# A change to a kernel

A Trainium2 kernel in raw Bass. Each change is traced through the code before it is run; then its result is given, and at the end why.

## The inputs

From the reference program:

~~~python
kernel_name = 'mk_decoder_preln_d4_seqx_r4_181b19'
~~~

The reference program's inputs, by name, type and shape:

~~~text
x: float32 [2, 512, 256]
ctx_1024: float32 [2, 1024, 256]
fside_BxSxS2_0: float32 [2, 512, 1024]
mask_BxS2_if1: int32 [2, 1024]
mask_BxSxS2_ik1: int32 [2, 512, 1024]
L0_attn_ln1_w: float32 [256]
L0_attn_ln1_b: float32 [256]
L0_attn_conv_w: float32 [256, 1, 4]
L0_attn_conv_b: float32 [256]
L0_attn_qk_w: float32 [256, 256]
L0_attn_v_w: float32 [256, 256]
L0_attn_g_w: float32 [256, 256]
L0_attn_g_b: float32 [256]
L0_attn_o_w: float32 [256, 256]
L0_attn_onorm_w: float32 [256]
L0_attn_onorm_b: float32 [256]
L0_attn_gamma_attn: float32 [16, 1, 1]
L0_attn_ln2_w: float32 [256]
L0_attn_ln2_b: float32 [256]
L0_attn_gate_w: float32 [1024, 256]
L0_attn_up_w: float32 [1024, 256]
L0_attn_down_w: float32 [256, 1024]
L0_attn_gamma1: float32 [256]
L0_attn_gamma2: float32 [256]
L0_ffn_A: float32 [6, 100, 16]
L0_ffn_B: float32 [6, 16, 256]
L0_ffn_w_gate: float32 [256, 6]
L0_ffn_wt_w: float32 [256, 256]
L0_ffn_wt_b: float32 [256]
L0_ffn_wd_w: float32 [256, 256]
L0_ffn_wd_b: float32 [256]
L0_ffn_scale: float32 [1]
L1_attn_time_mix_k: float32 [256]
L1_attn_time_mix_v: float32 [256]
L1_attn_time_mix_r: float32 [256]
L1_attn_W_k: float32 [256, 256]
L1_attn_W_v: float32 [256, 256]
L1_attn_W_r: float32 [256, 256]
L1_attn_W_o: float32 [256, 256]
L1_attn_time_decay: float32 [256]
L1_attn_time_first: float32 [256]
L1_xattn_W0: float32 [256, 256]
L1_xattn_W1: float32 [256, 256]
L1_ffn_w1: float32 [1024, 256]
L1_ffn_b1: float32 [1024]
L1_ffn_w2: float32 [256, 1024]
L1_ffn_b2: float32 [256]
L2_attn_w_qkv: float32 [3072, 256]
L2_attn_w_proj: float32 [256, 1024]
L2_attn_b_proj: float32 [256]
L2_xattn_wq_k: float32 [256, 256]
L2_xattn_wq_b: float32 [256]
L2_xattn_wk_k: float32 [256, 256]
L2_xattn_wk_b: float32 [256]
L2_xattn_wv_k: float32 [256, 256]
L2_xattn_wv_b: float32 [256]
L2_xattn_wo_k: float32 [256, 256]
L2_xattn_wo_b: float32 [256]
L2_ffn_Win: float32 [256, 64]
L2_ffn_bin_: float32 [64]
L2_ffn_W1: float32 [64, 16]
L2_ffn_b1: float32 [64, 16]
L2_ffn_W2: float32 [64, 16]
L2_ffn_b2: float32 [64]
L2_ffn_Wout: float32 [64, 256]
L2_ffn_bout: float32 [256]
L3_attn_W_attn: float32 [256, 768]
L3_attn_b_attn: float32 [768]
L3_attn_W_proj: float32 [256, 256]
L3_attn_b_proj: float32 [256]
L3_attn_temperature: float32 [1]
L3_xattn_Wq: float32 [1024, 256]
L3_xattn_bq: float32 [1024]
L3_xattn_Wk: float32 [1024, 256]
L3_xattn_bk: float32 [1024]
L3_xattn_Wv: float32 [1024, 256]
L3_xattn_bv: float32 [1024]
L3_xattn_Wo: float32 [256, 1024]
L3_xattn_bo: float32 [256]
L3_ffn_W1: float32 [1024, 256]
L3_ffn_b1: float32 [1024]
L3_ffn_W2: float32 [256, 1024]
L3_ffn_b2: float32 [256]
~~~

## The kernel

This version passes the check below. Parts that the changes do not touch are left out, as marked.

~~~python
from contextlib import ExitStack, contextmanager
import numpy as np
from concourse import bass, mybir
from concourse.alu_op_type import AluOpType as OP
ACT = mybir.ActivationFunctionType
AX = mybir.AxisListType
F32 = mybir.dt.float32
BF16 = mybir.dt.bfloat16
I32 = mybir.dt.int32
B, S, D, S2 = 2, 512, 256, 1024
NT = B * S
P = 128
DC = D // P
FF = 1024
FC = FF // P
H = 16
E_, L_, R_ = 6, 100, 16
LN_EPS = 1e-5
BIG = 1e30
FMIN = float(np.finfo(np.float32).min)
ROUND = 12582912.0
FX = 4096.0
FXMAX = 8 * FX - 1
HALF = 0.49998
# ... lines 25 to 28 left out
          "L1_attn_time_first", "L1_ffn_b2", "L2_attn_b_proj", "L2_xattn_wo_b", "L2_ffn_bout",
          "L3_attn_b_proj", "L3_xattn_bo", "L3_ffn_b2"]
VEC1024 = ["L1_ffn_b1", "L2_ffn_b1", "L3_ffn_b1"]
VCOL, _n = {}, 0
for _v in VEC256:
    VCOL[_v] = _n
    _n += 2
for _v in VEC1024:
    VCOL[_v] = _n
    _n += 8
for _v in ("L2_ffn_bin_", "L2_ffn_b2", "L0_ffn_scale", "L3_attn_temperature"):
    VCOL[_v] = _n
    _n += 1
NVEC = _n
MHA = {
    "L2_attn": dict(groups=8, heads=2, rows=64, dh=64, keys=S, causal=False, kind="fixed"),
    "L2_xattn": dict(groups=4, heads=4, rows=32, dh=16, keys=S2, causal=False, kind="grouped"),
    "L3_attn": dict(groups=4, heads=4, rows=32, dh=16, keys=S, causal=True, kind="alibi"),
    "L3_xattn": dict(groups=8, heads=2, rows=64, dh=64, keys=S, causal=True, kind="causal"),
}
class Tok:
    def __init__(self, ch, n, loop):
        self.ch, self.n, self.loop = ch, n, loop
class Chan:
    def __init__(self, nc, ctx, name, step=1):
        self.sem, self.step, self.n, self.name = ctx.enter_context(nc.semaphore(name)), step, 0, name
class Loop:
    def __init__(self, i, trips, start):
        self.i, self.trips, self.start, self.open, self.per = i, trips, start, True, None
class Prog:
    def __init__(self, nc, ctx, aps, counts, seen):
        self.nc, self.ctx, self.a = nc, ctx, aps
        self.pe, self.dve, self.act, self.pool, self.sp = nc.tensor, nc.vector, nc.scalar, nc.gpsimd, nc.sync
        self.c = {n: Chan(nc, ctx, "s_" + n) for n in ("pe", "dve", "act", "pool")}
        self.loop, self.waited = None, {}
        self.counts, self.seen = counts, seen
        self.dma_chans = []
    def mark(self, eng, ins):
        ch = self.c[eng]
        ins.then_inc(ch.sem, 1)
        ch.n += 1
        return Tok(ch, ch.n, self.loop)
    def E(self, ins):
        return self.mark("pe", ins)
    def V(self, ins):
        return self.mark("dve", ins)
    def A(self, ins):
        return self.mark("act", ins)
    def G(self, ins):
        return self.mark("pool", ins)
    def dma_chan(self, name):
        ch = Chan(self.nc, self.ctx, "d_" + name, 16)
        self.dma_chans.append(ch)
        return ch
    def dma(self, ch, out, in_, eng=None):
        (eng or self.sp).dma_start(out, in_).then_inc(ch.sem, 16)
        ch.n += 16
        return Tok(ch, ch.n, self.loop)
    def W(self, eng, *toks):
        flat, todo = {}, list(toks)
        while todo:
            t = todo.pop()
            if isinstance(t, (list, tuple)):
                todo += t
            elif t is not None:
                flat.setdefault(t.ch.name, []).append(t)
        for name, ts in flat.items():
            for t in sorted(ts, key=lambda t: -t.n):
                if t.loop is not None and t.loop.open:
                    value, key = t.n + t.loop.i * self.counts[t.loop.name][name], t.n
                elif t.loop is not None:
                    value = t.n + (t.loop.trips - 1) * t.loop.per[name]
                    key = value
                else:
                    value = key = t.n
                k = (id(eng), name)
                if key <= self.waited.get(k, 0):
                    continue
                self.waited[k] = key
                eng.wait_ge(t.ch.sem, value)
    def now(self, *names):
        return [Tok(self.c[n], self.c[n].n, self.loop) for n in names if self.c[n].n]
    def plain(self, eng, name):
        if self.loop is not None:
            eng.wait_ge(self.c[name].sem, 1)
    def meet(self, *dma):
        toks = self.now("pe", "dve", "act", "pool")
        for eng in (self.pe, self.dve, self.act, self.pool, self.sp):
            self.W(eng, toks, *dma)
    @contextmanager
    def fori(self, name, trips):
        self.meet()
        every = list(self.c.values()) + self.dma_chans
        start = {ch.name: ch.n for ch in every}
        self.counts.setdefault(name, {})
        with self.nc.Fori(0, trips) as i:
            loop = Loop(i, trips, start)
            loop.name = name
            for ch in every:
                self.counts[name].setdefault(ch.name, 0)
            self.loop, self.waited = loop, {}
            for eng in (self.pe, self.dve, self.act, self.pool, self.sp):
                for n in ("pe", "dve", "act", "pool"):
                    ch = self.c[n]
                    if self.counts[name][ch.name]:
                        eng.wait_ge(ch.sem, start[ch.name] + i * self.counts[name][ch.name])
            yield i
            per = {ch.name: ch.n - start[ch.name] for ch in every}
        self.seen[name] = {k: v for k, v in per.items() if v}
        loop.per, loop.open = per, False
        for ch in every:
            ch.n = start[ch.name] + trips * per[ch.name]
        self.loop, self.waited = None, {}
        self.meet()
def view(t, off, *dims):
    n = int(np.prod(dims))
    ap = t[:, off:off + n]
    if len(dims) == 1:
        return ap
    names = "abcd"[:len(dims)]
    pat = "p (" + " ".join(names) + ") -> p " + " ".join(names)
    return ap.rearrange(pat, **{k: v for k, v in zip(names[1:], dims[1:])})
def decoder(nc, a, stages, counts, seen):
    ctx = ExitStack()
    with ctx:
        def sb(name, cols, dt=F32):
            return ctx.enter_context(nc.sbuf_tensor(name, [P, cols], dt))
        g = Prog(nc, ctx, a, counts, seen)
        g.X = view(sb("resid", DC * NT), 0, DC, NT)
        g.Hn = view(sb("normed", DC * NT), 0, DC, NT)
        g.ctxK = view(sb("ctx_keys", 16 * D), 0, 16, D)
        g.ctxT = view(sb("ctx_feat", DC * B * S2), 0, DC, B * S2)
        g.WA = sb("arena_a", 8192)
        g.WB = sb("arena_b", 8192)
        g.work = sb("work", 19 * 1024)
        g.wst = sb("head_weights", 3 * DC * P + P + 8)
        g.vec = sb("vecs", NVEC)
        g.one = sb("mean_matrix", P)
        g.iden = sb("identity", P)
        g.small = sb("small", 256)
        g.ps = ctx.enter_context(nc.psum_tensor("ps", [P, 4096], F32))
        g.ring = [None] * 4
        g.ring_i = 0
        g.d_in = g.dma_chan("in")
        g.d_ctx = g.dma_chan("ctx")
        g.d_w = g.dma_chan("w")
        g.d_w2 = g.dma_chan("w2")
        g.d_st = g.dma_chan("stage")
        g.d_out = g.dma_chan("out")
        g.dma(g.d_in, g.vec[:, :], a["vecs"])
        g.dma(g.d_in, g.iden[:, :], a["ident"])
        t_in = g.dma(g.d_in, g.X, a["xT"].rearrange("(c p) t -> p c t", p=P))
        g.dma(g.d_ctx, g.ctxK, a["ctx_keys"].rearrange("(k p) d -> p k d", p=P), nc.scalar)
        g.t_ctx = g.dma(g.d_ctx, g.ctxT, a["ctxT"].rearrange("(c p) t -> p c t", p=P), nc.scalar)
        g.V(nc.vector.memset(g.one[:, :], 1.0 / D))
        const = sb("constants", 3)
        g.eps, g.ln15, g.e9 = (const[:, j:j + 1] for j in range(3))
        for ap, value in ((g.eps, LN_EPS), (g.ln15, 15 * float(np.log(2.0))), (g.e9, 1e-9)):
            g.V(nc.vector.memset(ap, value))
        g.meet(t_in, g.t_ctx)
        g.resid = [t_in, t_in]
        for s in stages:
            STAGES[s](g)
            g.meet()
            g.ring = [None] * 4
        t_out = g.dma(g.d_out, a["out"].rearrange("(c p) t -> p c t", p=P), g.X)
        g.W(nc.sync, t_out)
def vcol(g, name, c=0):
    return g.vec[:, VCOL[name] + c:VCOL[name] + c + 1]
def slot(g):
    i = g.ring_i
    g.ring_i = (i + 1) % 4
    g.W(g.pe, g.ring[i])
    return i, g.ps[:, i * 1024:(i + 1) * 1024]
def half(n):
    return slice(n * S, (n + 1) * S)
def layernorm(g, src, dst, ready, sq, tmp, w=None, b=None, put=None):
# ... lines 206 to 209 left out
    for n in range(B):
        g.W(g.pe, ready[n])
        for c in range(DC):
            mm = g.pe.matmul(mean[:, half(n)], one, src[:, c, half(n)], start=c == 0, stop=c == DC - 1)
        t1.append(g.E(mm))
    t2 = []
    for n in range(B):
        g.W(g.dve, t1[n], ready[n])
        for c in range(DC):
            t = g.V(g.dve.tensor_tensor(dst[:, c, half(n)], src[:, c, half(n)], mean[:, half(n)], OP.subtract))
        t2.append(t)
    g.ring[im] = t2[-1]
    t3 = []
    for n in range(B):
        g.W(g.act, t2[n])
        t3.append(g.A(g.act.activation(sq[:, :, half(n)], dst[:, :, half(n)], ACT.Square)))
    t4 = []
    for n in range(B):
        g.W(g.pe, t3[n])
        for c in range(DC):
            mm = g.pe.matmul(var[:, half(n)], one, sq[:, c, half(n)], start=c == 0, stop=c == DC - 1)
        t4.append(g.E(mm))
    t6 = []
    for n in range(B):
        g.W(g.act, t4[n])
        t5 = g.A(g.act.activation(tmp[:, half(n)], var[:, half(n)], ACT.Ln, bias=g.eps))
        g.W(g.act, t5)
        t6.append(g.A(g.act.activation(tmp[:, half(n)], tmp[:, half(n)], ACT.Exp, scale=-0.5)))
    g.ring[iv] = t6[-1]
    out = []
    for n in range(B):
        g.W(g.dve, t6[n])
        for c in range(DC):
            last = w is None
            o = put(c, n) if last and put is not None else dst[:, c, half(n)]
            t = g.V(g.dve.tensor_tensor(o, dst[:, c, half(n)], tmp[:, half(n)], OP.mult))
            if not last:
                g.W(g.dve, t)
                o = put(c, n) if put is not None else dst[:, c, half(n)]
                t = g.V(g.dve.tensor_scalar(o, dst[:, c, half(n)], vcol(g, w, c), vcol(g, b, c), OP.mult, OP.add))
        out.append(t)
    return tuple(out)
def project(g, wT, src, kts, mts, evac, ready, src_ap=None):
    out = []
    for m in range(mts):
        i, ps = slot(g)
        for n in range(B):
            g.W(g.pe, ready[n] if isinstance(ready, tuple) else ready)
            for k in range(kts):
                rhs = src_ap(k, n) if src_ap else src[:, k, half(n)]
                mm = g.pe.matmul(ps[:, half(n)], wT[:, k, m * P:(m + 1) * P], rhs, start=k == 0, stop=k == kts - 1)
        t = g.E(mm)
        g.ring[i] = evac(m, ps, t)
        out.append(g.ring[i])
    return out
def add_resid(g, bias=None, scale=None):
    toks = []
    def evac(m, ps, t):
        g.W(g.dve, t)
        if bias is None:
            t = g.V(g.dve.tensor_tensor(g.X[:, m, :], ps, g.X[:, m, :], OP.add))
        else:
            t = g.V(g.dve.scalar_tensor_tensor(out=g.X[:, m, :], in0=ps, scalar=vcol(g, bias, m),
                                               in1=g.X[:, m, :], op0=OP.add, op1=OP.add))
        g.resid = [t, t]
        return t
    return evac
def load(g, ch, dst, src, *after):
    g.W(g.sp, *after)
    return g.dma(ch, dst, src)
def l0_attn(g):
    a = g.a
    A, Bt, w = g.WA, g.WB, g.work
    tw = load(g, g.d_w, A[:, :], a["w_l0_attn"])
    W = {n: view(A, i * 512, 2, 256) for i, n in enumerate(("qk", "v", "g", "o"))}
# ... lines 285 to 289 left out
    K = 1024
# ... lines 291 to 298 left out
    t1 = layernorm(g, g.X, hin, g.resid, sq, tmp)
    z = g.G(g.pool.memset(hpad[:, :, :, 0:3], 0.0))
    t2 = layernorm(g, hin, g.Hn, t1, sq, tmp, "L0_attn_ln1_w", "L0_attn_ln1_b",
                   put=lambda c, n: hpad[:, c, n, 3:])
    g.W(g.dve, z)
    tx = []
    for c in range(DC):
# ... lines 306 to 308 left out
        for j in range(1, 4):
            g.W(g.dve, t)
            t = g.V(g.dve.scalar_tensor_tensor(out=xc[:, c], in0=hpad[:, c, :, j:j + S], scalar=vcol(g, f"cw{j}", c),
                                               in1=xc[:, c], op0=OP.mult, op1=OP.add))
        tx.append(t)
    t = g.V(g.dve.memset(ones, 1.0))
    g.W(g.dve, t)
    td = []
    for c in range(DC):
# ... lines 318 to 321 left out
        g.W(g.dve, t)
        td.append(t)
    t = g.V(g.dve.tensor_scalar(rdec, dec, 1e-6, None, OP.add))
    g.W(g.dve, t)
# ... lines 326 to 328 left out
    def ev_qk(m, ps, t):
        g.W(g.act, t)
        g.A(g.act.activation(kk[:, m, :], ps, ACT.Copy))
        return g.A(g.act.activation(sq[:, m, :], ps, ACT.Square))
    tq = project(g, W["qk"], xcf, DC, DC, ev_qk, tx[-1])
    def ev_v(m, ps, t):
        g.W(g.act, t)
        return g.A(g.act.activation(v[:, m, :], ps, ACT.Copy))
    tv = project(g, W["v"], xcf, DC, DC, ev_v, tx[-1])
    for m in range(DC):
        i, ps = slot(g)
        g.W(g.pe, tq[m])
        for n in range(B):
            mm = g.pe.matmul(ps[:, half(n)], blk, sq[:, m, half(n)], start=True, stop=True)
        t = g.E(mm)
        g.W(g.dve, t)
        t = g.V(g.dve.tensor_scalar(tmp, ps, 1e-24, None, OP.max))
        g.ring[i] = t
        g.W(g.act, t)
        t = g.A(g.act.activation(tmp, tmp, ACT.Ln, scale=2.0 ** 30))
# ... lines 349 to 353 left out
    def ev_g(m, ps, t):
        g.W(g.act, t)
        return g.A(g.act.activation(gate[:, m, :], ps, ACT.Sigmoid, bias=vcol(g, "L0_attn_g_b", m)))
# ... lines 357 to 379 left out
    def ev_o(m, ps, t):
        g.W(g.act, t)
        return g.A(g.act.activation(ao[:, m, :], ps, ACT.Copy))
# ... lines 383 to 392 left out
    sil = [view(w, 15 * K, NT), view(w, 16 * K, NT)]
    ts = [None, None]
    th = None
    for m in range(FC):
        def ev_gate(_, ps, t):
            g.W(g.act, t, ts[m % 2])
            g.tsil = g.A(g.act.activation(sil[m % 2], ps, ACT.Silu))
            return g.tsil
        def ev_up(_, ps, t):
            g.W(g.dve, t, g.tsil)
            ts[m % 2] = g.V(g.dve.tensor_tensor(hid[:, m, :], ps, sil[m % 2], OP.mult))
            return ts[m % 2]
        project(g, Wg[:, :, m * P:(m + 1) * P], h2, DC, 1, ev_gate, tn)
        th = project(g, Wu[:, :, m * P:(m + 1) * P], h2, DC, 1, ev_up, tn)[0]
    def ev_d(m, ps, t):
        g.W(g.dve, t)
        t = g.V(g.dve.scalar_tensor_tensor(out=x2[:, m, :], in0=ps, scalar=vcol(g, "L0_attn_gamma2", m),
                                           in1=x2[:, m, :], op0=OP.mult, op1=OP.add))
        g.W(g.dve, t)
        t2 = g.V(g.dve.tensor_tensor(g.X[:, m, :], g.X[:, m, :], x2[:, m, :], OP.add))
        g.resid = [t2, t2]
        return t
# ... lines 415 to 444 left out
        g.ring[i] = t
        g.resid[b] = t
def l0_ffn(g):
# ... lines 448 to 452 left out
    WT, WD = view(Bt, 3500, 2, D), view(Bt, 4100, 2, D)
# ... lines 454 to 487 left out
    PT = view(w, 3 * K, E_, NT)
# ... lines 489 to 524 left out
        g.ring[i] = te
# ... lines 526 to 576 left out
def l1_attn(g):
# ... lines 578 to 580 left out
    W = {n: view(Bt, i * 512, 2, 256) for i, n in enumerate(("k", "v", "r", "o"))}
# ... lines 582 to 600 left out
    flat = {n: x.rearrange("p c b s -> p c (b s)") for n, x in mixed.items()}
    g.W(g.pe, tw)
    def copy_to(dst, func=ACT.Copy):
        def ev(m, ps, t):
            g.W(g.act, t)
            return g.A(g.act.activation(dst[:, m, :], ps, func))
        return ev
# ... lines 608 to 626 left out
    sp, sn = view(A, 4200, 2, B, S), view(g.WB, 4200 - 100, 2, B, S)
# ... lines 628 to 630 left out
    def clamp_exp(dst, t):
        g.W(g.dve, t)
        t = g.V(g.dve.tensor_scalar(dst, dst, -30.0, None, OP.max))
        g.W(g.act, t)
        return g.A(g.act.activation(dst, dst, ACT.Exp))
    te = []
    for c in range(DC):
        p0, p1 = pb[:, c, :, 0:S], pb[:, c, :, 1:]
        t = g.V(g.dve.scalar_tensor_tensor(out=sp[:, c], in0=p0, scalar=vcol(g, "L1_attn_time_decay", c),
                                           in1=p1, op0=OP.add, op1=OP.subtract))
        t1_ = g.V(g.dve.tensor_tensor(sn[:, c], kb[:, c], p1, OP.subtract))
        te.append(clamp_exp(sp[:, c], t))
        te.append(clamp_exp(sn[:, c], t1_))
        t = g.V(g.dve.tensor_scalar(uk[:, c], kb[:, c], vcol(g, "L1_attn_time_first", c), None, OP.add))
        g.W(g.dve, t)
# ... lines 646 to 648 left out
        t1_ = g.V(g.dve.tensor_tensor(sc[:, c], uk[:, c], mx[:, c], OP.subtract))
        te.append(clamp_exp(so[:, c], t))
        te.append(clamp_exp(sc[:, c], t1_))
    g.W(g.dve, te, tv)
    for c in range(DC):
        t = g.V(g.dve.tensor_tensor(sn[:, c], sn[:, c], vb[:, c], OP.mult))
        g.W(g.dve, t)
        for b in range(B):
            tq = g.V(g.dve.tensor_tensor_scan(qb[:, c, b, 1:], sp[:, c, b], sn[:, c, b], 0.0, OP.mult, OP.add))
        t = g.V(g.dve.tensor_tensor(mx[:, c], so[:, c], sc[:, c], OP.add))
        g.W(g.act, t)
# ... lines 660 to 672 left out
def l1_xattn(g):
# ... lines 674 to 676 left out
    W = [view(Bt, 0, 2, D), view(Bt, 512, 2, D)]
# ... lines 678 to 680 left out
    u = view(w, 3 * K, 2, NT)
    tu = list(layernorm(g, g.X, u, g.resid, sq, tmp))
    g.W(g.dve, tmk)
    tmk = g.V(g.dve.tensor_scalar(madd, mraw, 0.0, FMIN, OP.is_equal, OP.mult))
    key = view(w, 5 * K, 2, NT)
    prob = [view(w, (7 + j) * K, S2) for j in range(4)]
    PT = [view(w, 11 * K, 8, S), view(w, 15 * K, 8, S)]
# ... lines 688 to 691 left out
    for hop in range(2):
        def ev(m, ps, t):
            g.W(g.act, t)
            return g.A(g.act.activation(key[:, m, :], ps, ACT.Copy))
        tk = project(g, W[hop], u, DC, DC, ev, tuple(tu))
        g.W(g.pe, tk)
        for b in range(B):
            for qt in range(4):
# ... lines 700 to 702 left out
                for hf in range(2):
                    for c in range(DC):
                        mm = g.pe.matmul(ps[:, half(hf)], key[:, c, q0:q0 + P],
                                         g.ctxT[:, c, b * S2 + hf * S:b * S2 + (hf + 1) * S], start=c == 0, stop=c == 1)
                t = g.E(mm)
                nm, su, rs = (sm[:, o + j:o + j + 1] for o in (0, 8, 16))
                g.W(g.dve, t, pfree[j])
                t = g.ring[i] = g.V(g.dve.tensor_tensor_reduce(prob[j], ps, madd[:, b, :], -1.0, BIG * 3e8, OP.add,
                                                               OP.min, nm))
                g.W(g.act, t)
# ... lines 713 to 722 left out
                g.W(g.act, t, ptfree[b])
                tpt = g.ring[i] = g.A(g.act.activation(PT[b][:, :, qt * P:(qt + 1) * P],
                                                       ps.rearrange("p (k t) -> p k t", k=8), ACT.Copy))
                n_u += 1
# ... lines 727 to 733 left out
            g.W(g.dve, t)
            t = g.ring[i] = g.V(g.dve.tensor_tensor(u[:, :, half(b)], ps.rearrange("p (c s) -> p c s", c=2),
                                                    u[:, :, half(b)], OP.add))
            tu[b] = t
# ... lines 738 to 740 left out
def quantize(g, src, dst, tmp, sc, ready, engine=None):
    am, s, inv, al = (sc[:, i:i + 1] for i in range(4))
    g.W(g.dve, ready)
    t = g.V(g.dve.tensor_reduce(am, src, AX.X, OP.max, apply_absolute_value=True))
    g.W(g.pool, t)
    t = g.G(g.pool.partition_all_reduce(al, am, P, bass.bass_isa.ReduceOp.max))
    g.W(g.dve, t)
    t = g.V(g.dve.tensor_scalar(s, al, 1e-6, 1.0 / 127, OP.max, OP.mult))
# ... lines 749 to 777 left out
    def ev1(m, ps, t):
        g.W(g.act, t, tb1)
        return g.A(g.act.activation(hid[:, m, :], ps, ACT.Gelu, scale=ss[:, 0:1], bias=b1s[:, m:m + 1]))
# ... lines 781 to 791 left out
    def ev2(m, ps, t):
        g.W(g.dve, t)
        t = g.V(g.dve.tensor_scalar(o[:, m, :], ps, ss[:, 1:2], b2s[:, m:m + 1], OP.mult, OP.add))
        g.W(g.dve, t)
        t2 = g.V(g.dve.tensor_tensor(g.X[:, m, :], g.X[:, m, :], o[:, m, :], OP.add))
        g.resid = [t2, t2]
        return t
    project(g, W2q.rearrange("p (c f) -> p c f", c=FC), hidq.rearrange("p (c t) -> p c t", c=FC), FC, DC, ev2,
            [tq, tw2])
def mha(g, name):
    a, w, K = g.a, g.work, 1024
    cf = MHA[name]
    kind, nh, rows, keys = cf["kind"], cf["heads"], cf["rows"], cf["keys"]
    cross = name.endswith("xattn")
    nk = keys // P
    src = g.ctxT if cross else g.Hn
    kstride = S2 if cross else S
    q = [view(w, h * K, NT) for h in range(nh)]
    kT = view(w, 4 * K, B, keys)
    v = view(w, 6 * K, B, nk, P)
    NP = 3
    prob = [view(w, (8 + j) * K, keys) for j in range(NP)]
    PT = [view(w, (11 + 4 * j) * K, nh, nk, P) for j in range(2)]
# ... lines 815 to 817 left out
    sm = view(g.small, 0, 64)
    fixed = kind == "fixed"
    A, Bt = g.WA, g.WB
    fx = [view(A, o, K) for o in (0, K, 2 * K, 3 * K, 6 * K, 7 * K)] if fixed else None
    oT = view(A, 0, 8, NT) if not fixed and kind != "grouped" else None
    if fixed:
        oT = view(Bt, 0, 8, NT)
        sgn = [view(A, 4096 + j * 512, 512) for j in range(2)]
        nint = [view(A, 5120 + j * 512, 512).bitcast(I32) for j in range(2)]
    if kind == "grouped":
        G = view(A, 0, B, 4, S2)
        NEG = view(Bt, 0, B, 4, S2)
# ... lines 830 to 837 left out
        oT = None
    if kind in ("alibi", "causal"):
        rel = view(Bt, 0, S)
        tr = load(g, g.d_w, rel, a["rel" if kind == "alibi" else "causal"])
        g.W(g.dve, tr)
        g.W(g.pool, tr)
        if kind == "alibi":
            slopes = g.wst[:, 768 + P + 2:768 + P + 2 + nh]
            bias = [view(Bt, (1 + h) * S, S) for h in range(nh)]
    zero = []
    g.meet()
    for h in range(nh):
        zero.append(g.G(g.pool.memset(q[h], 0.0)))
    if kind == "grouped":
        oT = None
    scale = {"fixed": 1.0, "grouped": 0.25, "alibi": 0.25, "causal": 0.125}[kind]
    if kind == "alibi":
        rt = view(g.small, 100, 1)
        t = g.V(g.dve.reciprocal(rt, vcol(g, "L3_attn_temperature")))
        g.W(g.dve, t)
        t = g.V(g.dve.tensor_scalar(rt, rt, 0.25, None, OP.mult))
        g.W(g.dve, t)
        scale = rt
    wsrc = a["w_" + name]
    if kind == "grouped":
        oT = g.ctxK.rearrange("p k d -> p (k d)").rearrange("p (g t) -> p g t", t=NT)
    with g.fori(name, cf["groups"]) as gi:
        g.ring = [None] * 4
        g.ring_i = 0
        tw = g.dma(g.d_st, g.wst[:, 0:768], wsrc[gi])
        tw = g.dma(g.d_st, bqk, a["bqk_" + name][gi])
        tw = g.dma(g.d_st, bv, a["bv_" + name][gi].partition_broadcast(P))
        if kind == "alibi":
            tw = g.dma(g.d_st, slopes, a["slopes"][gi].partition_broadcast(P))
        for e in (g.pe, g.dve, g.act, g.pool):
            g.W(e, tw)
        if kind == "alibi":
            for h in range(nh):
                g.plain(g.pool, "pool")
                tb = g.G(g.pool.tensor_scalar(bias[h], rel, slopes[:, h:h + 1], 1.0, OP.mult, OP.mult))
        def fixed_point(src_ps, t, dst, sc_out, parts, st):
            y, s_ = st
            g.W(g.act, t)
            t = g.A(g.act.activation(y, src_ps, ACT.Copy, scale=FX))
            g.W(g.act, t)
            tf = t
            t1 = g.A(g.act.activation(s_, y, ACT.Sign))
            g.W(g.dve, t1)
            t = g.V(g.dve.tensor_scalar(y, y, FXMAX, -FXMAX, OP.min, OP.max))
            g.W(g.dve, t)
            n_ = s_.bitcast(I32)
            t = g.V(g.dve.scalar_tensor_tensor(out=n_, in0=s_, scalar=-HALF, in1=y, op0=OP.mult, op1=OP.add))
            g.W(g.dve, t)
            for d_, p0, p1 in parts:
                t = g.V(g.dve.tensor_scalar(d_, n_[p0:p1] if p1 - p0 < P else n_, sc_out, None, OP.mult))
            return tf, t
        i, ps = slot(g)
        for n in range(B):
            for c in range(DC):
                mm = g.pe.matmul(ps[:, half(n)], ws[0][:, c, :], g.Hn[:, c, half(n)], start=c == 0, stop=c == 1)
        t = g.E(mm)
        if fixed:
            parts = [(q[h][h * rows:(h + 1) * rows, :], h * rows, (h + 1) * rows) for h in range(nh)]
            g.ring[i], tq = fixed_point(ps, t, None, 0.125, parts, (fx[0], fx[1]))
        else:
            g.W(g.dve, t)
            for h in range(nh):
                r0 = h * rows
                tq = g.V(g.dve.tensor_scalar(q[h][r0:r0 + rows, :], ps[r0:r0 + rows, :], bqk[r0:r0 + rows, 0:1],
                                             scale if isinstance(scale, float) else scale[r0:r0 + rows, :],
                                             OP.add, OP.mult))
            g.ring[i] = tq
        kf = kT.rearrange("p b k -> p (b k)")
        for b2 in range(max(1, keys * B // NT)):
            i, ps = slot(g)
            for n in range(2):
                k0 = b2 * NT + n * S if keys == S2 else n * kstride
                for c in range(DC):
                    mm = g.pe.matmul(ps[:, half(n)], ws[1][:, c, :], src[:, c, k0:k0 + S], start=c == 0, stop=c == 1)
            t = g.E(mm)
            if fixed:
                g.ring[i], tk = fixed_point(ps, t, None, 1.0 / FX, [(kf, 0, P)], (fx[2], fx[3]))
            else:
                g.W(g.act, t)
                tk = g.ring[i] = g.A(g.act.activation(kf[:, b2 * NT:b2 * NT + NT], ps, ACT.Identity, bias=bqk[:, 1:2]))
        for b2 in range(B * nk // 8):
            i, ps = slot(g)
# ... lines 925 to 932 left out
            if fixed:
                g.ring[i], tv = fixed_point(ps, t, None, 1.0 / FX, [(vf.rearrange("p k d -> p (k d)"), 0, P)],
                                            (fx[4], fx[5]))
            else:
                g.W(g.dve, t)
                tv = g.ring[i] = g.V(g.dve.tensor_tensor(vf[:, b2 * 8:b2 * 8 + 8, :],
                                                         ps.rearrange("p (k d) -> p k d", k=8),
                                                         bv.unsqueeze(1).broadcast_to([P, 8, P]), OP.add))
        g.W(g.pe, tq, tk, tv)
        if kind == "alibi":
            g.W(g.dve, tb)
        g.W(g.pe, g.ring)
        units = [(b, qt, h) for b in range(B) for qt in range(4) for h in range(nh)]
        s_free, t_free, o_free = [None] * 2, [None] * 2, [None] * 2
# ... lines 947 to 949 left out
        def nkeys(qt):
            return (qt + 1) * P if cf["causal"] else keys
        def front(u):
            b, qt, h = units[u]
            n = nkeys(qt)
            sps = g.ps[:, (u % 2) * 1024:(u % 2) * 1024 + n]
            g.W(g.pe, s_free[u % 2])
            q0 = b * S + qt * P
            for o in range(0, n, S):
                e_ = min(n, o + S)
                mm = g.pe.matmul(sps[:, o:e_], q[h][:, q0:q0 + P], kT[:, b, o:e_], start=True, stop=True)
            t = g.E(mm)
            j = u % NP
            p = prob[j][:, 0:n]
            nm, su = sm[:, j:j + 1], sm[:, 8 + j:9 + j]
            if fixed:
                g.W(g.act, t)
                z = u % 2
                t1 = g.A(g.act.activation(sgn[z][:, 0:n], sps, ACT.Sign))
                g.W(g.dve, t, t1, st.get(("n", z)))
                t = g.V(g.dve.scalar_tensor_tensor(out=nint[z][:, 0:n], in0=sgn[z][:, 0:n], scalar=-HALF, in1=sps,
                                                   op0=OP.mult, op1=OP.add))
                s_free[u % 2] = t
                g.W(g.pool, t, p_free[j])
                g.plain(g.pool, "pool")
                t = g.G(g.pool.tensor_scalar(p, nint[z][:, 0:n], FXMAX, -FXMAX, OP.min, OP.max))
                st["n", z] = t
                g.W(g.act, t)
                st[u] = g.A(g.act.activation(p, p, ACT.Exp, scale=1.0 / FX, accum_out=su))
            else:
                g.W(g.dve, t, p_free[j])
                if kind == "grouped":
                    add = NEG[:, b, qt, :]
                elif kind == "alibi":
                    add = bias[h][:, S - n:S]
                else:
                    add = rel[:, S - n:S]
                g.plain(g.dve, "dve")
                t = s_free[u % 2] = g.V(g.dve.tensor_tensor_reduce(p, sps, add, -1.0, BIG * 3e8, OP.add, OP.min, nm))
                g.W(g.act, t)
                st[u] = g.A(g.act.activation(p, p, ACT.Exp, scale=-1.0, bias=nm, accum_out=su))
        def mid(u):
            b, qt, h = units[u]
            n = nkeys(qt)
            j = u % NP
            p = prob[j][:, 0:n]
            su, rs = sm[:, 8 + j:9 + j], sm[:, 16 + j:17 + j]
            g.W(g.dve, st[u])
            t = g.V(g.dve.reciprocal(rs, su))
            g.W(g.dve, t)
            if fixed:
                t = g.V(g.dve.tensor_scalar(rs, rs, FX, None, OP.mult))
                g.W(g.dve, t)
                st["m", u] = g.V(g.dve.tensor_scalar(p, p, rs, 8388607.5, OP.mult, OP.add))
            elif kind == "grouped":
                st["m", u] = g.V(g.dve.scalar_tensor_tensor(out=p, in0=p, scalar=rs, in1=G[:, b, qt, :], op0=OP.mult,
                                                            op1=OP.mult))
            else:
                g.W(g.pool, t)
                g.plain(g.pool, "pool")
                st["m", u] = g.G(g.pool.tensor_scalar(p, p, rs, 1.0, OP.mult, OP.mult))
        def back(u):
            nonlocal n_t
            b, qt, h = units[u]
            n = nkeys(qt)
            j = u % NP
            p = prob[j][:, 0:n]
            r = (u // nh) % 2
            g.W(g.pe, st["m", u])
            for o in range(0, n, S):
                z = n_t % 2
                n_t += 1
                nt = (min(n, o + S) - o) // P
                tps = g.ps[:, 2048 + z * S:2048 + z * S + nt * P]
                g.W(g.pe, t_free[z])
                for kt in range(nt):
                    mm = g.pe.transpose(tps[:, kt * P:(kt + 1) * P], p[:, o + kt * P:o + (kt + 1) * P], g.iden[:, :])
                t = p_free[j] = g.E(mm)
                dst = PT[r][:, h, o // P:o // P + nt, :].rearrange("p k t -> p (k t)")
                if fixed:
                    g.W(g.dve, t, pt_free[r])
                    t = g.V(g.dve.tensor_scalar(dst, tps, -8388608.0, 0.0, OP.add, OP.max))
                else:
                    g.W(g.act, t, pt_free[r])
                    t = g.A(g.act.activation(dst, tps, ACT.Copy))
                t_free[z] = t
            st["b", u] = t
            if h == nh - 1:
                ops = g.ps[:, 3072 + r * S:3072 + r * S + P]
                g.W(g.pe, [st["b", u - x] for x in range(nh)], o_free[r])
                nt = n // P
                for kt in range(nt):
                    for h2 in range(nh):
                        mm = g.pe.matmul(ops[h2 * rows:(h2 + 1) * rows, :], v[:, b, kt, h2 * rows:(h2 + 1) * rows],
                                         PT[r][:, h2, kt, :], start=kt == 0, stop=kt == nt - 1)
                t = pt_free[r] = g.E(mm)
                g.W(g.act, t)
                q0 = b * S + qt * P
                o_free[r] = g.A(g.act.activation(oT[:, gi, q0:q0 + P], ops, ACT.Copy))
        n_u = len(units)
        for u in range(n_u + 2):
# ... lines 1051 to 1057 left out
def out_project(g, name, oT, wo_at, bias, ready):
    n = MHA[name]["groups"]
    wo = view(wo_at, 0, n, D)
    tw = load(g, g.d_w, wo, g.a["wo_" + name])
    g.W(g.pe, tw)
    project(g, wo, oT, n, DC, add_resid(g, bias), ready)
def norm_for(g):
    w, K = g.work, 1024
    return layernorm(g, g.X, g.Hn, g.resid, view(w, 0, 2, NT), view(w, 2 * K, NT))
def fixed_in_place(g, x, tmp, n_cols, t, pre):
    g.W(g.dve, t)
    t = g.V(g.dve.tensor_scalar(x, x, pre, FXMAX, OP.mult, OP.min))
    g.W(g.dve, t)
    t = g.V(g.dve.tensor_scalar(x, x, -FXMAX, None, OP.max))
    g.W(g.act, t)
    t = g.A(g.act.activation(tmp, x, ACT.Sign))
    g.W(g.dve, t)
    ti = tmp.bitcast(I32)
    t = g.V(g.dve.scalar_tensor_tensor(out=ti, in0=tmp, scalar=-HALF, in1=x, op0=OP.mult, op1=OP.add))
    g.W(g.dve, t)
    return g.V(g.dve.tensor_scalar(x, ti, 1.0 / FX, None, OP.mult))
def l2_attn(g):
# ... lines 1080 to 1082 left out
    for m in range(8):
        t.append(fixed_in_place(g, oT[:, m, :], view(g.work, m * 1024, NT), NT, None, 1.0))
    wo = view(g.WA, 0, 8, D)
    tw = load(g, g.d_w, wo, g.a["wo_L2_attn"])
    g.W(g.pe, tw)
    y, z = view(g.work, 8 * 1024, 2, NT), view(g.work, 10 * 1024, 2, NT)
    def ev(m, ps, t):
        g.W(g.act, t)
        t = t0 = g.A(g.act.activation(y[:, m, :], ps, ACT.Identity, bias=vcol(g, "L2_attn_b_proj", m)))
        t = fixed_in_place(g, y[:, m, :], z[:, m, :], NT, t, FX)
        g.W(g.dve, t)
        t = g.V(g.dve.tensor_tensor(g.X[:, m, :], g.X[:, m, :], y[:, m, :], OP.add))
        g.resid = [t, t]
        return t0
    project(g, wo, oT, 8, DC, ev, t)
def l2_xattn(g):
    norm_for(g)
    oT = mha(g, "L2_xattn")
    out_project(g, "L2_xattn", oT, g.WA, "L2_xattn_wo_b", None)
def l2_ffn(g):
    a, w, K = g.a, g.work, 1024
    M = 64
# ... lines 1105 to 1115 left out
    def thin(wT, rhs, kts, dst, bias, ready):
        i, ps = slot(g)
        for n in range(B):
            g.W(g.pe, ready)
            for k in range(kts):
                mm = g.pe.matmul(ps[0:M, half(n)], wT[:, k, :], rhs[:, k, half(n)], start=k == 0, stop=k == kts - 1)
        t = g.E(mm)
        g.W(g.act, t)
        t = g.ring[i] = g.A(g.act.activation(dst[0:M], ps[0:M], ACT.Identity, bias=vcol(g, bias)[0:M]))
        return t
    t = thin(win, g.Hn, DC, s, "L2_ffn_bin_", t1)
    for m in range(FC):
        i, ps = slot(g)
        g.W(g.pe, t)
        for n in range(B):
            mm = g.pe.matmul(ps[:, half(n)], w1[0:M, m * P:(m + 1) * P], s[0:M, half(n)], start=True, stop=True)
        tp = g.E(mm)
        g.W(g.act, tp)
        th = g.ring[i] = g.A(g.act.activation(hid[:, m, :], ps, ACT.Relu, bias=vcol(g, "L2_ffn_b1", m)))
    t = thin(w2, hid, FC, g2, "L2_ffn_b2", th)
    ev = add_resid(g, "L2_ffn_bout")
    for m in range(DC):
        i, ps = slot(g)
        g.W(g.pe, t)
        for n in range(B):
            mm = g.pe.matmul(ps[:, half(n)], wo[0:M, m * P:(m + 1) * P], g2[0:M, half(n)], start=True, stop=True)
        g.ring[i] = ev(m, ps, g.E(mm))
def l3_attn(g):
    norm_for(g)
    oT = mha(g, "L3_attn")
    out_project(g, "L3_attn", oT, g.WB, "L3_attn_b_proj", None)
def l3_xattn(g):
    norm_for(g)
    oT = mha(g, "L3_xattn")
    out_project(g, "L3_xattn", oT, g.WB, "L3_xattn_bo", None)
def ternary(g, src, dst, tmp, sc, ready):
    n = P * 2048
    am, s, inv, al = (sc[:, i:i + 1] for i in range(4))
    g.W(g.dve, ready)
    t = g.V(g.dve.tensor_reduce(am, src, AX.X, OP.add, apply_absolute_value=True))
    g.W(g.pool, t)
    t = g.G(g.pool.partition_all_reduce(al, am, P, bass.bass_isa.ReduceOp.add))
    g.W(g.dve, t)
    t = g.V(g.dve.tensor_scalar(s, al, 1.0 / n, 1e-8, OP.mult, OP.max))
# ... lines 1160 to 1167 left out
def l3_ffn(g):
    a, w, K = g.a, g.work, 1024
    A = g.WA
# ... lines 1171 to 1177 left out
    def ev1(m, ps, t):
        g.W(g.act, t)
        return g.A(g.act.activation(hid[:, m, :], ps, ACT.Gelu, bias=vcol(g, "L3_ffn_b1", m)))
# ... lines 1181 to 1184 left out
STAGES = [l0_attn, l0_xattn, l0_ffn, l1_attn, l1_xattn, l1_ffn, l2_attn, l2_xattn, l2_ffn, l3_attn, l3_xattn, l3_ffn]
def kxm(w):
    k, m = w.shape
    return np.ascontiguousarray(w.reshape(k // P, P, m).transpose(1, 0, 2))
def head_pack(w, rows, dh):
    k = w.shape[0]
    out = np.zeros((k, H, rows), w.dtype)
    out[:, :, :dh] = w.reshape(k, H, dh)
    return out.reshape(k, H * rows)
def lay_out(i):
# ... lines 1195 to 1198 left out
    o["ctxT"] = np.ascontiguousarray(o["ctx_keys"].T)
    o["ident"] = np.eye(P, dtype=f)
    o["blockdiag"] = np.kron(np.eye(P // 16, dtype=f), np.ones((16, 16), f))
    vec = dict(i)
    for j in range(4):
        vec[f"cw{j}"] = i["L0_attn_conv_w"][:, 0, j]
    vec["gamma"] = np.repeat(i["L0_attn_gamma_attn"].reshape(H), D // H)
    vec["L2_ffn_b1"] = i["L2_ffn_b1"].reshape(FF)
    V = np.zeros((P, NVEC), f)
# ... lines 1208 to 1216 left out
    def packs(*ws):
        return np.concatenate([kxm(np.ascontiguousarray(w)).reshape(P, -1) for w in ws], axis=1)
    o["w_l0_attn"] = packs(*(i["L0_attn_" + n].T for n in ("qk_w", "v_w", "g_w", "o_w", "gate_w", "up_w", "down_w")))
    idx = np.linspace(0.0, 1.0, D // H, dtype=f)
    freqs = (f(10.0) ** idx)[None, :] * np.arange(H, dtype=f)[:, None]
    ang = np.arange(S, dtype=f)[:, None] * freqs.reshape(1, D)
    o["cos"] = np.ascontiguousarray(np.cos(ang.astype(np.float64)).astype(f).T)
    o["l0f_AT"] = np.ascontiguousarray(i["L0_ffn_A"].transpose(2, 0, 1).reshape(R_, E_ * L_))
# ... lines 1225 to 1229 left out
    o["rank"] = np.tile(np.arange(E_, 0, -1, dtype=f), (P, 1))
# ... lines 1231 to 1238 left out
    M = 64
# ... lines 1240 to 1247 left out
    wa, ba = i["L3_attn_W_attn"].reshape(D, 3, D), i["L3_attn_b_attn"].reshape(3, D)
    heads = {
        "L2_attn": ([wqkv[j].T for j in range(3)], [z1024] * 3, i["L2_attn_w_proj"].T),
        "L2_xattn": ([i[f"L2_xattn_w{n}_k"] for n in "qkv"], [i[f"L2_xattn_w{n}_b"] for n in "qkv"], i["L2_xattn_wo_k"]),
        "L3_attn": ([wa[:, j] for j in range(3)], [ba[j] for j in range(3)], i["L3_attn_W_proj"]),
        "L3_xattn": ([i["L3_xattn_W" + n].T for n in "qkv"], [i["L3_xattn_b" + n] for n in "qkv"], i["L3_xattn_Wo"].T),
    }
    for n, (ws, bs, wo) in heads.items():
        G, rows, dh = MHA[n]["groups"], MHA[n]["rows"], MHA[n]["dh"]
        wp = [kxm(head_pack(w, rows, dh)).reshape(P, DC, G, P) for w in ws]
        o["w_" + n] = np.ascontiguousarray(np.stack(wp).transpose(3, 1, 0, 2, 4)).reshape(G, P, 3 * DC * P)
        bp = [head_pack(b[None], rows, dh).reshape(G, P) for b in bs]
        o["bqk_" + n] = np.ascontiguousarray(np.stack(bp[:2], axis=2))
        o["bv_" + n] = np.ascontiguousarray(bp[2])
        o["wo_" + n] = kxm(np.ascontiguousarray(head_pack(np.ascontiguousarray(wo.T), rows, dh).T))
    j = np.arange(S)[None, :] - (S - P) - np.arange(P)[:, None]
    o["rel"] = np.where(j <= 0, j, -1e30).astype(f)
    o["causal"] = np.where(j <= 0, 0, -1e30).astype(f)
    start = 2.0 ** (-2.0 ** (-(np.log2(H) - 3)))
    o["slopes"] = np.array([start * start ** h for h in range(H)], f).reshape(4, 4)
    return o
COUNTS = {}
def build(arrays, stages=tuple(range(12))):
    from concourse import bacc
    def make(counts):
        nc = bacc.Bacc("TRN2", target_bir_lowering=False, num_devices=1)
        a = {n: nc.dram_tensor("in_" + n, x.shape, mybir.dt.from_np(x.dtype), kind="ExternalInput").ap()
             for n, x in arrays.items()}
        a["out"] = nc.dram_tensor("out_x", (D, NT), F32, kind="ExternalOutput").ap()
        seen = {}
        decoder(nc, a, stages, counts, seen)
        return nc, seen
    counts = {k: dict(v) for k, v in COUNTS.items()}
    nc, seen = make(counts)
    for k, v in seen.items():
        want = {x: y for x, y in COUNTS.get(k, {}).items() if y}
        if want != v:
            print("COUNTS", k, v)
            nc, seen = make({k: dict(v) for k, v in seen.items()})
            break
    return nc
def kernel(**inputs):
    from concourse.bass_utils import run_bass_kernel_spmd
    arrays = lay_out({k: np.asarray(v) for k, v in inputs.items()})
    nc = build(arrays)
    r = run_bass_kernel_spmd(nc, [{"in_" + k: v for k, v in arrays.items()}], core_ids=[0])
    return np.ascontiguousarray(r.results[0]["out_x"].T).reshape(B, S, D)
~~~

## The check

Each version is built for the chip and then run in the instruction-level simulator with its race detector on. The run must end, and the outputs must be finite and agree with the reference within bounds. A version can fail by a data race, a semaphore race, a deadlock, NaN or inf, wrong values, a read of memory that it has not written, or a refusal by the build. The simulator fills memory that was never written with NaN and refuses most reads of bytes that still belong to an earlier tile.

## Change 1, to the kernel above

~~~diff
--- before.py
+++ after.py
@@ -47,27 +47,24 @@
     "L3_xattn": dict(groups=8, heads=2, rows=64, dh=64, keys=S, causal=True, kind="causal"),
 }
 class Tok:
-    def __init__(self, ch, n, loop):
-        self.ch, self.n, self.loop = ch, n, loop
+    def __init__(self, ch, n):
+        self.ch, self.n = ch, n
 class Chan:
     def __init__(self, nc, ctx, name, step=1):
         self.sem, self.step, self.n, self.name = ctx.enter_context(nc.semaphore(name)), step, 0, name
-class Loop:
-    def __init__(self, i, trips, start):
-        self.i, self.trips, self.start, self.open, self.per = i, trips, start, True, None
 class Prog:
-    def __init__(self, nc, ctx, aps, counts, seen):
+    def __init__(self, nc, ctx, aps):
         self.nc, self.ctx, self.a = nc, ctx, aps
         self.pe, self.dve, self.act, self.pool, self.sp = nc.tensor, nc.vector, nc.scalar, nc.gpsimd, nc.sync
         self.c = {n: Chan(nc, ctx, "s_" + n) for n in ("pe", "dve", "act", "pool")}
-        self.loop, self.waited = None, {}
-        self.counts, self.seen = counts, seen
-        self.dma_chans = []
+        self.inner = {n: Chan(nc, ctx, "l_" + n) for n in ("pe", "dve", "act", "pool")}
+        self.d_st = Chan(nc, ctx, "l_dma", 16)
+        self.waited = {}
     def mark(self, eng, ins):
         ch = self.c[eng]
         ins.then_inc(ch.sem, 1)
         ch.n += 1
-        return Tok(ch, ch.n, self.loop)
+        return Tok(ch, ch.n)
     def E(self, ins):
         return self.mark("pe", ins)
     def V(self, ins):
@@ -77,69 +74,43 @@
     def G(self, ins):
         return self.mark("pool", ins)
     def dma_chan(self, name):
-        ch = Chan(self.nc, self.ctx, "d_" + name, 16)
-        self.dma_chans.append(ch)
-        return ch
+        return Chan(self.nc, self.ctx, "d_" + name, 16)
     def dma(self, ch, out, in_, eng=None):
         (eng or self.sp).dma_start(out, in_).then_inc(ch.sem, 16)
         ch.n += 16
-        return Tok(ch, ch.n, self.loop)
+        return Tok(ch, ch.n)
     def W(self, eng, *toks):
-        flat, todo = {}, list(toks)
+        todo = list(toks)
+        last = {}
         while todo:
             t = todo.pop()
             if isinstance(t, (list, tuple)):
                 todo += t
-            elif t is not None:
-                flat.setdefault(t.ch.name, []).append(t)
-        for name, ts in flat.items():
-            for t in sorted(ts, key=lambda t: -t.n):
-                if t.loop is not None and t.loop.open:
-                    value, key = t.n + t.loop.i * self.counts[t.loop.name][name], t.n
-                elif t.loop is not None:
-                    value = t.n + (t.loop.trips - 1) * t.loop.per[name]
-                    key = value
-                else:
-                    value = key = t.n
-                k = (id(eng), name)
-                if key <= self.waited.get(k, 0):
-                    continue
-                self.waited[k] = key
-                eng.wait_ge(t.ch.sem, value)
+            elif t is not None and t.n > last.get(t.ch.name, (0,))[0]:
+                last[t.ch.name] = t.n, t.ch
+        for name, (n, ch) in last.items():
+            if n > self.waited.get((id(eng), name), 0):
+                self.waited[id(eng), name] = n
+                eng.wait_ge(ch.sem, n)
     def now(self, *names):
-        return [Tok(self.c[n], self.c[n].n, self.loop) for n in names if self.c[n].n]
-    def plain(self, eng, name):
-        if self.loop is not None:
-            eng.wait_ge(self.c[name].sem, 1)
+        return [Tok(self.c[n], self.c[n].n) for n in names if self.c[n].n]
     def meet(self, *dma):
         toks = self.now("pe", "dve", "act", "pool")
         for eng in (self.pe, self.dve, self.act, self.pool, self.sp):
             self.W(eng, toks, *dma)
     @contextmanager
-    def fori(self, name, trips):
+    def fori(self, trips):
         self.meet()
-        every = list(self.c.values()) + self.dma_chans
-        start = {ch.name: ch.n for ch in every}
-        self.counts.setdefault(name, {})
+        outer, outer_waited, self.c = self.c, self.waited, self.inner
         with self.nc.Fori(0, trips) as i:
-            loop = Loop(i, trips, start)
-            loop.name = name
+            self.waited = {}
+            every = list(self.inner.values()) + [self.d_st]
             for ch in every:
-                self.counts[name].setdefault(ch.name, 0)
-            self.loop, self.waited = loop, {}
-            for eng in (self.pe, self.dve, self.act, self.pool, self.sp):
-                for n in ("pe", "dve", "act", "pool"):
-                    ch = self.c[n]
-                    if self.counts[name][ch.name]:
-                        eng.wait_ge(ch.sem, start[ch.name] + i * self.counts[name][ch.name])
+                ch.n = 0
             yield i
-            per = {ch.name: ch.n - start[ch.name] for ch in every}
-        self.seen[name] = {k: v for k, v in per.items() if v}
-        loop.per, loop.open = per, False
-        for ch in every:
-            ch.n = start[ch.name] + trips * per[ch.name]
-        self.loop, self.waited = None, {}
-        self.meet()
+            self.meet()
+            self.nc.all_engine_barrier(sems_to_clear=range(every[0].sem.num, every[-1].sem.num + 1))
+        self.c, self.waited = outer, outer_waited
 def view(t, off, *dims):
     n = int(np.prod(dims))
     ap = t[:, off:off + n]
@@ -148,12 +119,12 @@
     names = "abcd"[:len(dims)]
     pat = "p (" + " ".join(names) + ") -> p " + " ".join(names)
     return ap.rearrange(pat, **{k: v for k, v in zip(names[1:], dims[1:])})
-def decoder(nc, a, stages, counts, seen):
+def decoder(nc, a, stages):
     ctx = ExitStack()
     with ctx:
         def sb(name, cols, dt=F32):
             return ctx.enter_context(nc.sbuf_tensor(name, [P, cols], dt))
-        g = Prog(nc, ctx, a, counts, seen)
+        g = Prog(nc, ctx, a)
         g.X = view(sb("resid", DC * NT), 0, DC, NT)
         g.Hn = view(sb("normed", DC * NT), 0, DC, NT)
         g.ctxK = view(sb("ctx_keys", 16 * D), 0, 16, D)
@@ -173,7 +144,6 @@
         g.d_ctx = g.dma_chan("ctx")
         g.d_w = g.dma_chan("w")
         g.d_w2 = g.dma_chan("w2")
-        g.d_st = g.dma_chan("stage")
         g.d_out = g.dma_chan("out")
         g.dma(g.d_in, g.vec[:, :], a["vecs"])
         g.dma(g.d_in, g.iden[:, :], a["ident"])
@@ -861,7 +831,7 @@
     wsrc = a["w_" + name]
     if kind == "grouped":
         oT = g.ctxK.rearrange("p k d -> p (k d)").rearrange("p (g t) -> p g t", t=NT)
-    with g.fori(name, cf["groups"]) as gi:
+    with g.fori(cf["groups"]) as gi:
         g.ring = [None] * 4
         g.ring_i = 0
         tw = g.dma(g.d_st, g.wst[:, 0:768], wsrc[gi])
@@ -873,7 +843,6 @@
             g.W(e, tw)
         if kind == "alibi":
             for h in range(nh):
-                g.plain(g.pool, "pool")
                 tb = g.G(g.pool.tensor_scalar(bias[h], rel, slopes[:, h:h + 1], 1.0, OP.mult, OP.mult))
         def fixed_point(src_ps, t, dst, sc_out, parts, st):
             y, s_ = st
@@ -971,7 +940,6 @@
                                                    op0=OP.mult, op1=OP.add))
                 s_free[u % 2] = t
                 g.W(g.pool, t, p_free[j])
-                g.plain(g.pool, "pool")
                 t = g.G(g.pool.tensor_scalar(p, nint[z][:, 0:n], FXMAX, -FXMAX, OP.min, OP.max))
                 st["n", z] = t
                 g.W(g.act, t)
@@ -984,7 +952,6 @@
                     add = bias[h][:, S - n:S]
                 else:
                     add = rel[:, S - n:S]
-                g.plain(g.dve, "dve")
                 t = s_free[u % 2] = g.V(g.dve.tensor_tensor_reduce(p, sps, add, -1.0, BIG * 3e8, OP.add, OP.min, nm))
                 g.W(g.act, t)
                 st[u] = g.A(g.act.activation(p, p, ACT.Exp, scale=-1.0, bias=nm, accum_out=su))
@@ -1006,7 +973,6 @@
                                                             op1=OP.mult))
             else:
                 g.W(g.pool, t)
-                g.plain(g.pool, "pool")
                 st["m", u] = g.G(g.pool.tensor_scalar(p, p, rs, 1.0, OP.mult, OP.mult))
         def back(u):
             nonlocal n_t
@@ -1266,25 +1232,13 @@
     start = 2.0 ** (-2.0 ** (-(np.log2(H) - 3)))
     o["slopes"] = np.array([start * start ** h for h in range(H)], f).reshape(4, 4)
     return o
-COUNTS = {}
 def build(arrays, stages=tuple(range(12))):
     from concourse import bacc
-    def make(counts):
-        nc = bacc.Bacc("TRN2", target_bir_lowering=False, num_devices=1)
-        a = {n: nc.dram_tensor("in_" + n, x.shape, mybir.dt.from_np(x.dtype), kind="ExternalInput").ap()
-             for n, x in arrays.items()}
-        a["out"] = nc.dram_tensor("out_x", (D, NT), F32, kind="ExternalOutput").ap()
-        seen = {}
-        decoder(nc, a, stages, counts, seen)
-        return nc, seen
-    counts = {k: dict(v) for k, v in COUNTS.items()}
-    nc, seen = make(counts)
-    for k, v in seen.items():
-        want = {x: y for x, y in COUNTS.get(k, {}).items() if y}
-        if want != v:
-            print("COUNTS", k, v)
-            nc, seen = make({k: dict(v) for k, v in seen.items()})
-            break
+    nc = bacc.Bacc("TRN2", target_bir_lowering=False, num_devices=1)
+    a = {n: nc.dram_tensor("in_" + n, x.shape, mybir.dt.from_np(x.dtype), kind="ExternalInput").ap()
+         for n, x in arrays.items()}
+    a["out"] = nc.dram_tensor("out_x", (D, NT), F32, kind="ExternalOutput").ap()
+    decoder(nc, a, stages)
     return nc
 def kernel(**inputs):
     from concourse.bass_utils import run_bass_kernel_spmd
~~~

### Trace

1. The diff, hunk by hunk.
 - `Tok` loses `loop`, and class `Loop` goes.
 - `Prog` gains `self.inner` (semaphores `l_pe`, `l_dve`, `l_act`, `l_pool`) and `self.d_st` (`l_dma`, step 16).
 - `W` keeps the largest count per channel and waits on a constant.
 - `plain` is deleted, with its four calls in `mha`.
 - `fori` swaps `self.c` for `self.inner`, zeroes the Python counts, and ends each trip with `self.meet()` and `all_engine_barrier(sems_to_clear=...)`. The entry waits and the closing outer `meet()` go.
 - `decoder` drops `g.d_st = g.dma_chan("stage")`.
 - `build` drops the two-pass counting.
 No shape, tile, bank or operand of a compute instruction changes.

2. Names. `mha` still writes `g.dma(g.d_st, ...)`, and `g` is the `Prog`, whose constructor sets `self.d_st`. `decoder(nc, a, stages)` matches its new call, and `Prog(nc, ctx, a)` matches its constructor. `g.fori(cf["groups"])` has the single argument that the new signature takes. No printed line still uses `.loop`, `counts` or `plain`.

3. Does the cleared range cover exactly the five inner semaphores? The dictionary creates `l_pe`, `l_dve`, `l_act`, `l_pool` in that order, and `l_dma` follows at once. `every` has the same order, so the range runs from the first to the last. With numbers handed out in sequence it holds five, and the outer `s_*` and `d_*` are created before or after it.

4. Loop entry. `self.meet()` runs while `self.c` is still outer, so all five engines wait for all earlier compute, including the `q[h]` memsets of GpSimd and the reciprocal into `rt`. The load of `rel` was waited on by DVE and GpSimd before that. No wait inside the loop needs an outer token: `zero` and `tr` are settled outside, and `g.ring = [None] * 4` drops outer ring tokens on entry.

5. First trip. All inner semaphores are 0. SP issues three DMAs on `l_dma` (four for alibi), so the final `tw` is 48 (64 for alibi). PE, DVE, ACT and GpSimd each wait for that total. The Trainium skill's DMA page warns that an intermediate value of a shared semaphore does not say which bytes landed; the wait here is for the full sum of everything issued since zero, so it cannot pass early.

6. End of a trip. `now` makes a token with the final count for each inner channel that moved, and every engine waits on them. For example, in `L2_xattn` all engines wait for the final `l_pe`, `l_dve`, `l_act`. GpSimd marks nothing there, so its count 0 gives no token, which is right: in the grouped kind `mid` is on DVE, and the bias instruction belongs to alibi.
 Can an increment arrive after the clear? Compute increments are engine-attached and all have been waited for. SP does not itself wait on `l_dma`, but the other four did before reaching the barrier. Nothing is in flight when the clear starts.

7. Middle and last trips. With 4 groups, trip 2 begins with hardware counts 0 and the constants compiled for a first trip, so 48 again means this trip's DMAs. Could SP overwrite `g.wst` while PE still reads old weights? SP waits in `meet` for the last `l_pe` count and passes the barrier, so no. The buffers `prob`, `PT`, `sm` and the PSUM halves are ordered by the same point. The last trip clears too, so the next `mha` starts at zero; 8 groups differ only in the number of trips.

8. The rewritten `W`. Tokens on one channel count upwards, so the maximum implies the others. `waited` is replaced inside the loop by an empty map, so no wait is elided on the strength of an outer count, and none is elided across trips because the code is one body with cleared semaphores.

9. Removed `plain` waits. Each was for a count of at least 1. The alibi bias reads `slopes` (waited via `tw`) and `rel`. In `front` of the fixed kind GpSimd waits for `t, p_free[j]`; in the other kinds DVE waits for `t, p_free[j]` too. In `mid` GpSimd waits for the reciprocal's token. The data waits remain; `plain` ordered nothing specific.

10. After the loop. The outer `self.c` and `waited` return. Is the closing outer `meet` missed? Outer counts did not move during the loop, and the inner work, including ACT's last write of `oT`, was waited for by every engine in the last `meet`. `out_project` on PE can read `oT`, and SP can load `wo` over an arena.

11. Do inner tokens escape? In `L2_xattn` the loop uses 1 + 2 + 2 = 5 slots, leaving `ring_i` at 1 and inner tokens in `g.ring`. `out_project` calls `slot`, which waits on `g.ring[i]`. If that list still held them, PE would wait on a cleared `l_act` for ever. The old `W` would have skipped such a wait, since the closed-loop value lies under the outer `meet`. Whether `mha` empties the ring on its way out falls in omitted lines 1051 to 1057. The printed code does empty it on loop entry and after each stage. The point stays open.

12. PSUM. Within a trip, `g.W(g.pe, g.ring)` precedes the units. Across the loop end the full meeting covers all banks, so an unguarded ring slot after it could not collide.

13. Weighing. The clear is fenced on both sides, counts restart correctly, and data waits survive. The riskiest new access is the clear of `l_dma` and the four compute semaphores, closed by `self.meet()` directly ahead of the barrier. The one fault in view is a hang from stale ring tokens after the loop, which depends on an unseen line. The forecast leans to a pass, with deadlock as the clear alternative.

Verdict before the run: it passes the check (chance of passing: 57 in 100).

### Result

The version deadlocked.

~~~text
DeadlockException: Deadlock detected!
simulate(): machine quiescent with 47 timeline(s) still parked — deadlock:
  core 0 I-3021: parked on SemWait { wait: SyncWait { sync_type: semaphore, id: 106, ant_name: Some("l_act"), wait_mode: sem_ge_imm, wait_value: Some(1), wait_reg: None }, receive_overhead_ns: 29 }
  core 0 I-3038: parked on SemWait { wait: SyncWait { sync_type: semaphore, id: 100, ant_name: Some("s_pe"), wait_mode: sem_ge_imm, wait_value: Some(166), wait_reg: None }, receive_overhead_ns: 8 }
  core 0 I-3040: parked on SemWait { wait: SyncWait { sync_type: semaphore, id: 102, ant_name: Some("s_act"), wait_mode: sem_ge_imm, wait_value: Some(223), wait_reg: None }, receive_overhead_ns: 7 }
[cut]
~~~

## Trying a fix

Step 11 found this. Its mechanism fits the stuck `l_act` wait for 1: in `l2_attn`, stale `g.ring[0]` holds the trip's first ACT token, which the second output-projection slot awaits. The waits on `s_pe` 166 and `s_act` 223 likely follow. Emptying the ring in `fori` serves all four heads.

~~~diff
--- before.py
+++ after.py
@@ -112,4 +112,5 @@
             self.nc.all_engine_barrier(sems_to_clear=range(every[0].sem.num, every[-1].sem.num + 1))
         self.c, self.waited = outer, outer_waited
+        self.ring = [None] * 4
 def view(t, off, *dims):
     n = int(np.prod(dims))
~~~

No printed code after the loop can now wait on a cleared inner semaphore through the ring. Dropping the guards exposes no PSUM bank, because every trip ends with all engines waiting for the inner counts and then a barrier. The patch adds no instruction. What remains is that the deadlock may have hidden a fault in a later head or a race report over the clear; a pass is the likelier outcome. Chance of passing: 85 in 100.

The patched version passed the check.

The run confirms that emptying the ring after the loop is enough for the check; the patched version was not run on a chip. The patch cures the fault: the stale tokens are gone, not merely hidden. It gives up no order that is needed and no part of the change, since each trip's closing `self.meet()` and barrier already order its PSUM reads. No printed line shows another place to mend.

## Why change 1 failed

A token names a count since the last clear of its semaphore, so a wait built from it is sound only before the next clear. This follows from the code: `all_engine_barrier(sems_to_clear=...)` resets the counts, and the restored `outer_waited` has no inner entries that would elide the wait. Before the change the counts were never cleared, and `W` rebased closed-loop tokens to values that the closing outer `self.meet()` had covered. A chip would hang at the same wait (not run).

The trace in hindsight. Step 11 raised the right fault, then left it open on the omitted end of `mha`, and step 13 still leaned to a pass. Step 11 also tried only `L2_xattn`, whose five-slot count is right, and not the earlier `L2_attn`. There three slots leave `ring_i` at 3, so `project` meets a stale token at its second slot.

The printed code pointed to the fault. Every visible reset is on loop entry or after a whole stage, and `project` runs between them. That the left-out lines do not empty the ring is not shown in print; it follows from the stuck wait and from the pass once the reset alone was added. The removed `elif t.loop is not None` branch of `W` existed to translate tokens that outlive their loop, and nothing in the new `W` replaces it. Step 8 judged `W` only inside a loop and did not ask what the restored map does with an inner token.

Step 10 was right that the work is ordered after the loop, but that makes the stale wait needless without removing it. The DMA counts of step 5, 48 and 64, hold.

To carry over. When a loop's semaphores become separate and are cleared each trip, list every variable that still holds a loop token after the exit, such as a slot ring, and check that it is dropped, or that the wait helper skips it, before a wait is built from it.
